# A change to a kernel

A Trainium2 kernel in Tile for eight cores. Each change is traced through the code before it is run; then its result is given, and at the end why.

## The inputs

From the reference program:

~~~python
kernel_name = 'mk_prb_d1_jaxref_r8_58dbd1'
~~~

The reference program's inputs, by name, type and shape, before any split over the cores:

~~~text
L0_attn_x: bfloat16 [16, 512, 128]
L0_attn_ln_g: bfloat16 [128]
L0_attn_ln_b: bfloat16 [128]
L0_attn_Wq: bfloat16 [128, 128]
L0_attn_bq: bfloat16 [128]
L0_attn_Wk: bfloat16 [128, 128]
L0_attn_bk: bfloat16 [128]
L0_attn_Wv: bfloat16 [128, 128]
L0_attn_bv: bfloat16 [128]
L0_ffn_router_w: bfloat16 [8, 128]
L0_ffn_expert_bias: bfloat16 [8]
L0_ffn_w1: bfloat16 [8, 256, 128]
L0_ffn_w3: bfloat16 [8, 256, 128]
L0_ffn_w2: bfloat16 [8, 128, 256]
L0_ffn_sw1: bfloat16 [2, 256, 128]
L0_ffn_sw3: bfloat16 [2, 256, 128]
L0_ffn_sw2: bfloat16 [2, 128, 256]
~~~

## The kernel

This version passes the check below. Lines that stand in the diff are not repeated here, as marked.

~~~python
import ml_dtypes
import numpy as np
from concourse import mybir
import concourse.bass as bass
F32 = mybir.dt.float32
BF = mybir.dt.bfloat16
I32 = mybir.dt.int32
U32 = mybir.dt.uint32
AF = mybir.ActivationFunctionType
ALU = mybir.AluOpType
AX = mybir.AxisListType
EPS = 1e-5
SAFE_BOUND = 64.0
def input_shard_spec():
    return {"L0_attn_x": (("core_a", "core_b", "hbm"), None, None)}
def _consts():
    p = np.arange(128)
    ident = np.eye(128)
    blockones = (p[:, None] // 8 == np.arange(16)[None, :]).astype(np.float64)
    sel = np.zeros((128, 64))
    for j in range(4):
        for c in range(9):
# ... lines 23 to 31 stand in the diff
    out = outs[0]
    x = ins["L0_attn_x"]
    bfc_np, fc_np = _consts()
    bfc_d = nc.inline_tensor(bfc_np, name="bf_consts")
    fc_d = nc.inline_tensor(fc_np, name="f_consts")
    cw_d = nc.dram_tensor("cw_dram", [8, 1024], BF)
    with tc.sbuf_pool(name="sb", bufs=1) as sb, tc.sbuf_pool(name="work", bufs=2) as wk, tc.sbuf_pool(
        name="pp", bufs=6
    ) as pp, tc.psum_pool(name="psS", bufs=2) as psS, tc.psum_pool(name="psB", bufs=1) as psB:
        x_sb = sb.tile([128, 2, 4, 128], BF, name="x_sb")
        for b in range(2):
# ... lines 43 to 69 stand in the diff
        bv = sb.tile([1, 128], BF, name="bv")
        nc.gpsimd.dma_start(out=bv[:], in_=ins["L0_attn_bv"][:].rearrange("(o p) -> o p", o=1))
        rw_n = sb.tile([8, 128], BF, name="rw_n")
        nc.gpsimd.dma_start(out=rw_n[:], in_=ins["L0_ffn_router_w"][:, :])
        eb = sb.tile([128, 8], BF, name="eb")
# ... lines 75 to 130 stand in the diff
            if k == 0:
                fps[b] = psB.tile([128, 4, 128], F32, name="fp", tag="f")
            u = order[k]
            for qt in range(4):
                nc.tensor.matmul(
                    fps[b][:, qt],
                    lhsT=gg[:, b, u, qt * 128 : qt * 128 + 128],
                    rhs=w2T[:, u % 2, u // 2],
                    start=(k == 0 and qt == 0),
                    stop=(k == 19),
                    skip_group_check=True,
                )
# ... lines 143 to 239 stand in the diff
                        np_[:, t, i],
                        lhsT=sq[:, i, t // 4, (t % 4) * 128 : (t % 4) * 128 + 128],
                        rhs=blk,
# ... lines 243 to 263 stand in the diff
            for b in range(2):
                for h in range(16):
                    j, g = h // 4, h % 4
                    r = slice(32 * j, 32 * j + 32)
                    for qp in range(2):
                        s2 = psS.tile([128, 2, 512], F32, name="s2", tag="S")
# ... lines 270 to 276 stand in the diff
            cmt = sb.tile([16, 2, 4, 128], BF, name="cmt")
            for b in range(2):
                cp = psB.tile([16, 4, 128], BF, name="cmp", tag="m0")
                for qt in range(4):
                    nc.tensor.transpose(cp[:, qt], cmb[:, b, qt], ident)
                nc.vector.tensor_copy(cmt[:, b], cp[:])
# ... lines 283 to 390 stand in the diff
~~~

## The check

Each version is built for the chip and then run in the instruction-level simulator with its race detector on. The run must end, and the outputs must be finite and agree with the reference within bounds. A version can fail by a data race, a semaphore race, a deadlock, NaN or inf, wrong values, a read of memory that it has not written, or a refusal by the build. The simulator fills memory that was never written with NaN and refuses most reads of bytes that still belong to an earlier tile. Tile gives a tile its slot at its first write; tiles of one tag take their slots in the order in which the code first writes them, while other ready work may be reordered; a deadlock over slots is found when the kernel is built.

## Change 1, to the kernel above

~~~diff
--- before.py
+++ after.py
@@ -23,9 +23,8 @@
             sel[32 * j + c, 16 * j + c] = 1.0
     bfc = np.concatenate([ident, blockones, sel], axis=1).astype(ml_dtypes.bfloat16)
     mk = (p[:, None] % 32 // 8 == np.arange(4)[None, :]).astype(np.float32)
-    on = (p[:, None] % 32 == 8 * ((np.arange(4)[None, :] + 1) % 4)).astype(np.float32)
     iota = np.tile(np.arange(8, dtype=np.float32)[None, :], (128, 1))
-    fc = np.concatenate([mk, on, 1.0 - on, iota, np.eye(128)], axis=1).astype(np.float32)
+    fc = np.concatenate([mk, iota, np.eye(128)], axis=1).astype(np.float32)
     return bfc, fc
 def kernel(tc, ins, outs):
     nc = tc.nc
@@ -43,27 +42,27 @@
             nc.sync.dma_start(out=x_sb[:, b], in_=x[b].rearrange("(p j) d -> p j d", p=128))
         bfc = sb.tile([128, 208], BF, name="bfc")
         nc.scalar.dma_start(out=bfc[:], in_=bfc_d[:, :])
-        fc = sb.tile([128, 148], F32, name="fc")
-        nc.scalar.dma_start(out=fc[:], in_=fc_d[:, :])
+        fc = sb.tile([128, 140], F32, name="fc")
         ident, blk, sel = bfc[:, 0:128], bfc[:, 128:144], bfc[:, 144:208]
-        identf = fc[:, 20:148]
+        kmask, iota8, identf = fc[:, 0:4], fc[:, 4:12], fc[:, 12:140]
         w1T = sb.tile([128, 20, 128], BF, name="w1T")
         w3T = sb.tile([128, 20, 128], BF, name="w3T")
         w2T = sb.tile([128, 2, 10, 128], BF, name="w2T")
         xrT = sb.tile([128, 2, 512], BF, name="xrT")
+        wqkv = sb.tile([128, 3, 128], BF, name="wqkv")
         def tload(dst, src):
             nc.sync.dma_start(out=dst, in_=src, transpose=True)
         tload(w1T[:, 16:20].rearrange("p t h -> p (t h)"), ins["L0_ffn_sw1"].rearrange("e h d -> (e h) d"))
         tload(w1T[:, 0:8].rearrange("p t h -> p (t h)"), ins["L0_ffn_w1"][0:4].rearrange("e h d -> (e h) d"))
+        nc.sync.dma_start(out=fc[:], in_=fc_d[:, :])
+        for i, n in enumerate(("L0_attn_Wq", "L0_attn_Wk", "L0_attn_Wv")):
+            nc.sync.dma_start(out=wqkv[:, i], in_=ins[n][:, :])
+        tload(w1T[:, 8:16].rearrange("p t h -> p (t h)"), ins["L0_ffn_w1"][4:8].rearrange("e h d -> (e h) d"))
         tload(xrT[:].rearrange("p b t -> p (b t)"), x.rearrange("b t d -> (b t) d"))
-        tload(w1T[:, 8:16].rearrange("p t h -> p (t h)"), ins["L0_ffn_w1"][4:8].rearrange("e h d -> (e h) d"))
         tload(w3T[:, 16:20].rearrange("p t h -> p (t h)"), ins["L0_ffn_sw3"].rearrange("e h d -> (e h) d"))
         tload(w3T[:, 0:16].rearrange("p t h -> p (t h)"), ins["L0_ffn_w3"].rearrange("e h d -> (e h) d"))
         tload(w2T[:, :, 8:10].rearrange("p a e d -> p a (e d)"), ins["L0_ffn_sw2"].rearrange("e d h -> (e d) h"))
         tload(w2T[:, :, 0:8].rearrange("p a e d -> p a (e d)"), ins["L0_ffn_w2"].rearrange("e d h -> (e d) h"))
-        wqkv = sb.tile([128, 3, 128], BF, name="wqkv")
-        for i, n in enumerate(("L0_attn_Wq", "L0_attn_Wk", "L0_attn_Wv")):
-            nc.scalar.dma_start(out=wqkv[:, i], in_=ins[n][:, :])
         vecs = sb.tile([128, 3], BF, name="vecs")
         for i, n in enumerate(("L0_attn_ln_g", "L0_attn_ln_b", "L0_attn_bq")):
             nc.gpsimd.dma_start(out=vecs[:, i : i + 1], in_=ins[n][:].rearrange("(p o) -> p o", o=1))
@@ -75,56 +74,65 @@
         nc.gpsimd.dma_start(
             out=eb[:], in_=ins["L0_ffn_expert_bias"][:].rearrange("(o p) -> o p", o=1).to_broadcast([128, 8])
         )
-        onesb = sb.tile([128, 128], BF, name="onesb")
-        nc.vector.memset(onesb[:], 1.0)
         epsc = sb.tile([128, 2], F32, name="epsc")
         nc.vector.memset(epsc[:, 0:1], EPS)
         nc.vector.memset(epsc[:, 1:2], EPS * EPS)
+        onesb = sb.tile([128, 128], BF, name="onesb")
+        nc.vector.memset(onesb[:], 1.0)
         vp = sb.tile([128, 2, 4, 16, 32], BF, name="vp")
         nc.gpsimd.memset(vp[:], 0.0)
         nc.gpsimd.memset(vp[:, :, :, :, 8:9], 1.0)
-        warm = sb.tile([128, 1], F32, name="warm")
-        nc.scalar.activation(warm[:], epsc[:, 0:1], AF.Sqrt)
+        warm = sb.tile([128, 2], F32, name="warm")
+        nc.scalar.activation(warm[:, 0:1], epsc[:, 0:1], AF.Sqrt)
         mv = sb.tile([128, 2, 4, 2], F32, name="mv")
         rs = sb.tile([128, 2, 2, 4], F32, name="rs")
         xn = sb.tile([128, 2, 4, 128], BF, name="xn")
         xb = sb.tile([128, 2, 4, 128], BF, name="xb")
         xnT = sb.tile([128, 2, 512], BF, name="xnT")
         xaT = sb.tile([128, 2, 512], BF, name="xaT")
-        def norm(b):
+        def stats(b):
+            sts = []
             for j in range(4):
-                st = wk.tile([128, 6], F32, name="st")
+                st = wk.tile([128, 6], F32, name="st%d" % j)
                 nc.vector.bn_stats(st[:], x_sb[:, b, j])
-                nc.vector.bn_aggr(mv[:, b, j], st[:])
+                sts.append(st)
+                if j:
+                    nc.vector.bn_aggr(mv[:, b, j - 1], sts[j - 1][:])
+            nc.vector.bn_aggr(mv[:, b, 3], sts[3][:])
             nc.scalar.activation(rs[:, b, 0], mv[:, b, :, 1], AF.Sqrt, bias=epsc[:, 0:1])
             nc.scalar.activation(rs[:, b, 1], mv[:, b, :, 1], AF.Sqrt, bias=epsc[:, 1:2], scale=1.0 + EPS)
-            nc.vector.reciprocal(rs[:, b], rs[:, b])
-            for kind, dst, dT in ((0, xn, xnT), (1, xb, xaT)):
-                tp = psB.tile([128, 512], BF, name="tp", tag="m%d" % kind)
-                for j in range(4):
-                    nc.vector.tensor_scalar(
-                        dst[:, b, j], x_sb[:, b, j], mv[:, b, j, 0:1], rs[:, b, kind, j : j + 1], ALU.subtract, ALU.mult
-                    )
-                    nc.tensor.transpose(tp[:, j * 128 : j * 128 + 128], dst[:, b, j], ident)
-                if kind == 0:
-                    nc.vector.tensor_copy(dT[:, b], tp[:])
-                else:
-                    nc.vector.tensor_scalar(dT[:, b], tp[:], vecs[:, 0:1], vecs[:, 1:2], ALU.mult, ALU.add)
-        sg = sb.tile([128, 2, 20, 512], BF, name="sg")
-        gg = sg
+        def norm_rows(b, kind):
+            dst = (xn, xb)[kind]
+            for j in range(4):
+                nc.vector.tensor_scalar(
+                    dst[:, b, j], x_sb[:, b, j], mv[:, b, j, 0:1], rs[:, b, kind, j : j + 1], ALU.subtract, ALU.mult
+                )
+        tps = {}
+        def norm_t(b, kind, tag):
+            tp = tps[b, kind] = psB.tile([128, 512], BF, name="tp", tag=tag)
+            for j in range(4):
+                nc.tensor.transpose(tp[:, j * 128 : j * 128 + 128], (xn, xb)[kind][:, b, j], ident)
+        def norm_evac(b, kind):
+            if kind == 0:
+                nc.vector.tensor_copy(xnT[:, b], tps[b, 0][:])
+            else:
+                nc.vector.tensor_scalar(xaT[:, b], tps[b, 1][:], vecs[:, 0:1], vecs[:, 1:2], ALU.mult, ALU.add)
+        gg = sb.tile([128, 2, 20, 512], BF, name="gg")
         order = [16, 17, 18, 19] + list(range(16))
-        def ffn_h1(b, pair):
+        xcw = sb.tile([128, 8, 2, 512], BF, name="xcw")
+        def ffn_h1(s):
+            b, pair = s // 10, s % 10
             hp = psS.tile([128, 2, 512], F32, name="hp", tag="S")
             u = order[2 * pair]
             for i in range(2):
                 nc.tensor.matmul(hp[:, i], lhsT=w1T[:, u + i], rhs=xnT[:, b], start=True, stop=True)
-            nc.scalar.activation(sg[:, b, u : u + 2], hp[:], AF.Silu)
-        xcw = sb.tile([128, 8, 2, 512], BF, name="xcw")
-        def ffn_h3(b, u):
-            h3 = psB.tile([128, 512], F32, name="h3", tag="h3")
+            nc.scalar.activation(gg[:, b, u : u + 2], hp[:], AF.Silu)
+        def ffn_h3(b, k, tag="h3"):
+            u = order[k]
+            h3 = psB.tile([128, 512], F32, name="h3", tag=tag)
             rhs = xnT[:, b] if u >= 16 else xcw[:, u // 2, b]
             nc.tensor.matmul(h3[:], lhsT=w3T[:, u], rhs=rhs, start=True, stop=True)
-            nc.vector.tensor_tensor(gg[:, b, u], h3[:], sg[:, b, u], ALU.mult)
+            nc.vector.tensor_tensor(gg[:, b, u], h3[:], gg[:, b, u], ALU.mult)
         base = sb.tile([128, 2, 4, 128], F32, name="base")
         fps = {}
         def ffn_w2(b, k):
@@ -143,97 +151,107 @@
             if k == 19:
                 nc.vector.tensor_tensor(base[:, b], fps[b][:], x_sb[:, b], ALU.add)
         qT = sb.tile([128, 2, 512], BF, name="qT")
+        qx = sb.tile([128, 3, 2, 512], BF, name="qx")
         kT = sb.tile([128, 2, 512], BF, name="kT")
-        qg = sb.tile([128, 4, 2, 512], BF, name="qg")
         kg = sb.tile([128, 4, 2, 512], BF, name="kg")
-        def qkv(b):
-            pq = psB.tile([128, 512], F32, name="pq", tag="m0")
+        def QG(g, b, cols, r):
+            return qT[r, b, cols] if g == 0 else qx[r, g - 1, b, cols]
+        def q_part(b, tag):
+            pq = psB.tile([128, 512], F32, name="pq", tag=tag)
             nc.tensor.matmul(pq[:], lhsT=wqkv[:, 0], rhs=xaT[:, b], start=True, stop=True)
             nc.vector.tensor_scalar(qT[:, b], pq[:], vecs[:, 2:3], 8.0**-0.5, ALU.add, ALU.mult)
-            pk = psB.tile([128, 512], F32, name="pk", tag="m1")
+            for g in range(3):
+                nc.sync.dma_start(out=qx[:, g, b], in_=qT[:, b])
+        def k_part(b, tag):
+            pk = psB.tile([128, 512], F32, name="pk", tag=tag)
             nc.tensor.matmul(pk[:], lhsT=wqkv[:, 1], rhs=xaT[:, b], start=True, stop=True)
             nc.vector.tensor_copy(kT[:, b], pk[:])
-            pv = psB.tile([128, 4, 128], F32, name="pv", tag="m0")
+            for g in range(4):
+                nc.vector.tensor_scalar(kg[:, g, b], kT[:, b], kmask[:, g : g + 1], None, ALU.mult)
+        def v_part(b, tag):
+            pv = psB.tile([128, 4, 128], F32, name="pv", tag=tag)
             for kt in range(4):
                 nc.tensor.matmul(
                     pv[:, kt], lhsT=xaT[:, b, kt * 128 : kt * 128 + 128], rhs=wqkv[:, 2], start=True, stop=False
                 )
                 nc.tensor.matmul(pv[:, kt], lhsT=onesb[0:1, :], rhs=bv[:], start=False, stop=True)
             nc.vector.tensor_copy(vp[:, b, :, :, 0:8], pv[:].rearrange("p k (h d) -> p k h d", d=8))
-            for g in range(4):
-                nc.vector.tensor_scalar(
-                    kg[:, g, b], kT[:, b], fc[:, g : g + 1], fc[:, 4 + g : 5 + g], ALU.mult, ALU.add
-                )
-                nc.vector.tensor_scalar(qg[:, g, b], qT[:, b], fc[:, 8 + g : 9 + g], None, ALU.mult)
-        def router():
-            rp = psB.tile([128, 512], BF, name="rp", tag="m1")
+        bc = lambda ap, sh: ap.to_broadcast(sh)
+        rt = {}
+        def router_a(tag):
+            rp = psB.tile([128, 512], BF, name="rp", tag=tag)
             nc.tensor.transpose(rp[:, 0:8], rw_n[:], ident[0:8, 0:8])
-            rwT = sb.tile([128, 8], BF, name="rwT")
-            nc.vector.tensor_copy(rwT[:], rp[:, 0:8])
-            lp = psB.tile([128, 9, 8], F32, name="lp", tag="m1")
+            rt["rwT"] = sb.tile([128, 8], BF, name="rwT")
+            nc.vector.tensor_copy(rt["rwT"][:], rp[:, 0:8])
+        def router_b(tag):
+            rwT = rt["rwT"]
+            lp = psB.tile([128, 9, 8], F32, name="lp", tag=tag)
             for t in range(8):
                 lhs = xrT[:, t // 4].rearrange("d (p j) -> d j p", j=4)[:, t % 4]
                 nc.tensor.matmul(lp[:, t], lhsT=lhs, rhs=rwT[:], start=True, stop=True)
             nc.tensor.matmul(lp[:, 8], lhsT=onesb[:], rhs=rwT[:], start=True, stop=True)
-            bc = lambda ap, sh: ap.to_broadcast(sh)
             S = [128, 8, 8]
             srw = sb.tile([128, 8], F32, name="srw")
             nc.vector.tensor_copy(srw[:], lp[:, 8])
             lg = sb.tile(S, F32, name="lg")
-            t1 = sb.tile(S, F32, name="t1")
+            t1 = rt["t1"] = sb.tile(S, F32, name="t1")
             mu = mv[:].rearrange("p b j s -> p (b j) s")[:, :, 0:1]
             nc.vector.tensor_tensor(t1[:], bc(mu, S), bc(srw[:].unsqueeze(1), S), ALU.mult)
             nc.vector.tensor_tensor(lg[:], lp[:, 0:8], t1[:], ALU.subtract)
-            for b in range(2):
-                nc.vector.tensor_tensor(
-                    lg[:, 4 * b : 4 * b + 4],
-                    lg[:, 4 * b : 4 * b + 4],
-                    bc(rs[:, b, 0].unsqueeze(2), [128, 4, 8]),
-                    ALU.mult,
-                )
+            nc.vector.tensor_tensor(
+                lg[:].rearrange("p (b j) e -> p b j e", b=2),
+                lg[:].rearrange("p (b j) e -> p b j e", b=2),
+                bc(rs[:, :, 0].unsqueeze(3), [128, 2, 4, 8]),
+                ALU.mult,
+            )
             nc.vector.tensor_tensor(lg[:], lg[:], bc(eb[:].unsqueeze(1), S), ALU.add)
             mx = sb.tile(S, F32, name="mx")
             ix = sb.tile(S, U32, name="ix")
             for t in range(8):
                 nc.vector.max(mx[:, t], lg[:, t])
-                nc.vector.max_index(ix[:, t], mx[:, t], lg[:, t])
-            ixf = sb.tile([128, 8, 2], F32, name="ixf")
-            nc.vector.tensor_copy(ixf[:], ix[:, :, 0:2])
             df = sb.tile([128, 8], F32, name="df")
             nc.vector.tensor_tensor(df[:], mx[:, :, 0], mx[:, :, 1], ALU.subtract)
-            th = sb.tile([128, 8], F32, name="th")
+            th = rt["th"] = sb.tile([128, 8], F32, name="th")
             nc.scalar.activation(th[:], df[:], AF.Tanh, scale=0.5)
+            for t in range(8):
+                nc.vector.max_index(ix[:, t], mx[:, t], lg[:, t])
+            ixf = rt["ixf"] = sb.tile([128, 8, 2], F32, name="ixf")
+            nc.vector.tensor_copy(ixf[:], ix[:, :, 0:2])
+        def router_c(tag):
+            S = [128, 8, 8]
+            t1, th, ixf = rt["t1"], rt["th"], rt["ixf"]
             w12 = sb.tile([128, 2, 8], F32, name="w12")
+            cw = sb.tile(S, F32, name="cw")
+            cwb = sb.tile([128, 8, 8], BF, name="cwb")
+            iota = iota8.unsqueeze(1)
+            nc.vector.tensor_tensor(cw[:], bc(iota, S), bc(ixf[:, :, 0:1], S), ALU.is_equal)
+            nc.vector.tensor_tensor(t1[:], bc(iota, S), bc(ixf[:, :, 1:2], S), ALU.is_equal)
             nc.vector.tensor_scalar(w12[:, 0], th[:], 0.5, 0.5, ALU.mult, ALU.add)
             nc.vector.tensor_scalar(w12[:, 1], th[:], -0.5, 0.5, ALU.mult, ALU.add)
-            cw = sb.tile(S, F32, name="cw")
-            cwb = sb.tile(S, BF, name="cwb")
-            iota = fc[:, 12:20].unsqueeze(1)
-            for i, dst in ((0, cw), (1, t1)):
-                nc.vector.tensor_tensor(dst[:], bc(iota, S), bc(ixf[:, :, i : i + 1], S), ALU.is_equal)
-                nc.vector.tensor_tensor(dst[:], dst[:], bc(w12[:, i].unsqueeze(2), S), ALU.mult)
-            nc.vector.tensor_tensor(cwb[:], cw[:], t1[:], ALU.add)
-            cp = psB.tile([64, 128], BF, name="cp", tag="m1")
-            nc.tensor.transpose(cp[:], cwb[:].rearrange("p t e -> p (t e)"), ident)
+            nc.vector.tensor_tensor(cw[:], cw[:], bc(w12[:, 0].unsqueeze(2), S), ALU.mult)
+            nc.vector.tensor_tensor(t1[:], t1[:], bc(w12[:, 1].unsqueeze(2), S), ALU.mult)
+            nc.vector.tensor_tensor(cwb[:].rearrange("p e t -> p t e"), cw[:], t1[:], ALU.add)
+            cp = psB.tile([64, 128], BF, name="cp", tag=tag)
+            nc.tensor.transpose(cp[:], cwb[:].rearrange("p e t -> p (e t)"), ident)
             cs = sb.tile([64, 128], BF, name="cs")
             nc.vector.tensor_copy(cs[:], cp[:])
-            dv = cw_d[:, :].rearrange("e (t p) -> t e p", t=8)
-            for t in range(8):
-                nc.sync.dma_start(out=dv[t], in_=cs[8 * t : 8 * t + 8, :])
-            cwB = sb.tile([128, 8, 2, 512], BF, name="cwB")
+            nc.sync.dma_start(out=cw_d[:, :].rearrange("e (t p) -> (e t) p", t=8), in_=cs[:])
+            cwB = sb.tile([128, 2, 8, 512], BF, name="cwB")
             for b in range(2):
                 nc.sync.dma_start(
-                    out=cwB[:, :, b], in_=cw_d[:, 512 * b : 512 * b + 512].unsqueeze(0).to_broadcast([128, 8, 512])
+                    out=cwB[:, b], in_=cw_d[:, 512 * b : 512 * b + 512].unsqueeze(0).to_broadcast([128, 8, 512])
                 )
             for b in range(2):
                 for e in range(8):
-                    nc.gpsimd.tensor_tensor(xcw[:, e, b], xnT[:, b], cwB[:, e, b], ALU.mult)
+                    nc.gpsimd.tensor_tensor(xcw[:, e, b], xnT[:, b], cwB[:, b, e], ALU.mult)
         flag = sb.tile([1, 1], I32, name="flag")
-        def bound():
-            sq = sb.tile([128, 2, 2, 512], BF, name="sq")
-            nc.gpsimd.tensor_tensor(sq[:, 0], qT[:], qT[:], ALU.mult)
-            nc.gpsimd.tensor_tensor(sq[:, 1], kT[:], kT[:], ALU.mult)
-            np_ = psB.tile([128, 8, 2, 16], F32, name="np", tag="m0")
+        sq = sb.tile([128, 2, 2, 512], BF, name="sq")
+        bd = {}
+        def squares(b):
+            nc.gpsimd.tensor_tensor(sq[:, 0, b], qT[:, b], qT[:, b], ALU.mult)
+            nc.gpsimd.tensor_tensor(sq[:, 1, b], kT[:, b], kT[:, b], ALU.mult)
+        def bound_a(tag):
+            np_ = psB.tile([128, 8, 2, 16], F32, name="np", tag=tag)
             for t in range(8):
                 for i in range(2):
                     nc.tensor.matmul(
@@ -243,21 +261,22 @@
                         start=True,
                         stop=True,
                     )
-            nm = sb.tile([128, 32], F32, name="nm")
-            nc.vector.tensor_reduce(nm[:], np_[:].rearrange("p t i h -> p (i h) t"), op=ALU.max, axis=AX.X)
-            tp = psB.tile([32, 128], F32, name="nmT", tag="m0")
-            nc.tensor.transpose(tp[:], nm[:], identf)
-            cm = sb.tile([32, 1], F32, name="cm32")
-            nc.vector.tensor_reduce(cm[:], tp[:], op=ALU.max, axis=AX.X)
-            rp = psB.tile([1, 32], F32, name="rowp", tag="m0")
-            nc.tensor.matmul(rp[:], lhsT=cm[:], rhs=identf[0:32, 0:32], start=True, stop=True)
+            bd["nm"] = sb.tile([128, 32], F32, name="nm")
+            nc.vector.tensor_reduce(bd["nm"][:], np_[:].rearrange("p t i h -> p (i h) t"), op=ALU.max, axis=AX.X)
+        def bound_b(tag):
+            tp = psB.tile([32, 128], F32, name="nmT", tag=tag)
+            nc.tensor.transpose(tp[:], bd["nm"][:], identf)
+            bd["cm"] = sb.tile([32, 1], F32, name="cm32")
+            nc.vector.tensor_reduce(bd["cm"][:], tp[:], op=ALU.max, axis=AX.X)
+        def bound_c(tag):
+            rp = psB.tile([1, 32], F32, name="rowp", tag=tag)
+            nc.tensor.matmul(rp[:], lhsT=bd["cm"][:], rhs=identf[0:32, 0:32], start=True, stop=True)
             row = sb.tile([1, 32], F32, name="row")
             nc.vector.tensor_copy(row[:], rp[:])
             nc.vector.tensor_tensor(row[:, 0:16], row[:, 0:16], row[:, 16:32], ALU.mult)
             bm = sb.tile([1, 1], F32, name="bm")
             nc.vector.tensor_reduce(bm[:], row[:, 0:16], op=ALU.max, axis=AX.X)
-            nc.vector.tensor_scalar(bm[:], bm[:], SAFE_BOUND * SAFE_BOUND, None, ALU.is_le)
-            nc.vector.tensor_copy(flag[:], bm[:])
+            nc.vector.tensor_scalar(flag[:], bm[:], SAFE_BOUND * SAFE_BOUND, None, ALU.is_le)
         def true_max():
             cmx = sb.tile([128, 2, 4, 16], F32, name="cmx")
             cmb = sb.tile([128, 2, 4, 16], BF, name="cmb")
@@ -270,7 +289,7 @@
                         for i in range(2):
                             q0 = (2 * qp + i) * 128
                             nc.tensor.matmul(
-                                s2[:, i], lhsT=qg[r, g, b, q0 : q0 + 128], rhs=kg[r, g, b], start=True, stop=True
+                                s2[:, i], lhsT=QG(g, b, slice(q0, q0 + 128), r), rhs=kg[r, g, b], start=True, stop=True
                             )
                         nc.vector.tensor_reduce(cmx[:, b, 2 * qp : 2 * qp + 2, h], s2[:], op=ALU.max, axis=AX.X)
             nc.vector.tensor_scalar(cmb[:], cmx[:], -1.0, None, ALU.mult)
@@ -283,108 +302,188 @@
             for h in range(16):
                 j, g = h // 4, h % 4
                 r = 32 * j + 8 * ((g + 1) % 4)
+                rr = slice(r, r + 1)
+                qd = qT[rr] if g == 0 else qx[rr, g - 1]
                 nc.sync.dma_start(
-                    out=qg[r : r + 1, g].rearrange("p b t -> p (b t)"),
-                    in_=cmt[h : h + 1].rearrange("p b q t -> p (b q t)"),
+                    out=qd.rearrange("p b t -> p (b t)"), in_=cmt[h : h + 1].rearrange("p b q t -> p (b q t)")
+                )
+                nc.sync.dma_start(
+                    out=kg[rr, g].rearrange("p b (c t) -> p (b c) t", t=128),
+                    in_=onesb[rr, :].unsqueeze(1).to_broadcast([1, 8, 128]),
                 )
         outt = sb.tile([128, 2, 4, 4, 4, 8], BF, name="outt")
-        def attn(b, g, filler):
-            av = psB.tile([128, 512], F32, name="av", tag="m0")
-            for kt in range(4):
-                ps = []
-                for jp in range(2):
-                    s = psS.tile([128, 2, 512], F32, name="s", tag="S")
-                    for i in range(2):
-                        r = slice(32 * (2 * jp + i), 32 * (2 * jp + i) + 32)
-                        nc.tensor.matmul(
-                            s[:, i],
-                            lhsT=kg[r, g, b, kt * 128 : kt * 128 + 128],
-                            rhs=qg[r, g, b],
-                            start=True,
-                            stop=True,
-                        )
-                    p = pp.tile([128, 2, 512], BF, name="p")
-                    nc.scalar.activation(p[:], s[:], AF.Exp)
-                    ps.append(p)
-                for f in filler:
-                    if next(f, None) is None:
-                        pass
-                for j in range(4):
+        yall = sb.tile([128, 2, 4, 4, 4, 8], F32, name="yall")
+        ptiles, avt = {}, {}
+        tiles = [(b, qh, g, kp, jp) for b in range(2) for qh in range(2) for g in range(4) for kp in range(2) for jp in range(2)]
+        def scores(t):
+            b, qh, g, kp, jp = tiles[t]
+            s = psS.tile([128, 2, 2, 256], F32, name="s", tag="S")
+            for k2 in range(2):
+                for i in range(2):
+                    r = slice(32 * (2 * jp + i), 32 * (2 * jp + i) + 32)
+                    kt = 2 * kp + k2
                     nc.tensor.matmul(
-                        av[32 * j : 32 * j + 32, :],
+                        s[:, i, k2],
+                        lhsT=kg[r, g, b, kt * 128 : kt * 128 + 128],
+                        rhs=QG(g, b, slice(qh * 256, qh * 256 + 256), r),
+                        start=True,
+                        stop=True,
+                    )
+            p = ptiles[t] = pp.tile([128, 2, 2, 256], BF, name="p")
+            nc.scalar.activation(p[:], s[:], AF.Exp)
+        def weighted(t):
+            b, qh, g, kp, jp = tiles[t]
+            if kp == 0 and jp == 0:
+                avt[b, qh, g] = psB.tile([128, 512], F32, name="av", tag="m0")
+            av, p = avt[b, qh, g], ptiles.pop(t)
+            for k2 in range(2):
+                for i in range(2):
+                    j, kt = 2 * jp + i, 2 * kp + k2
+                    nc.tensor.matmul(
+                        av[32 * j : 32 * j + 32, 0:256],
                         lhsT=vp[:, b, kt, 4 * j + g],
-                        rhs=ps[j // 2][:, j % 2],
+                        rhs=p[:, i, k2],
                         start=(kt == 0),
                         stop=(kt == 3),
                         skip_group_check=True,
                     )
-            avs = wk.tile([128, 512], BF, name="avs")
-            nc.vector.tensor_copy(avs[:], av[:])
-            yp = psB.tile([128, 4, 4, 16], F32, name="yp", tag="m1")
-            for qt in range(4):
+            if kp == 1 and jp == 1:
+                avs = wk.tile([128, 256], BF, name="avs")
+                nc.vector.tensor_copy(avs[:], av[:, 0:256])
+                return lambda: finish(b, qh, g, avs)
+        def finish(b, qh, g, avs):
+            yp = psB.tile([128, 2, 4, 16], F32, name="yp", tag="m1")
+            for q in range(2):
                 nc.tensor.matmul(
-                    yp[:, qt].rearrange("p j c -> p (j c)"),
-                    lhsT=avs[:, qt * 128 : qt * 128 + 128],
+                    yp[:, q].rearrange("p j c -> p (j c)"),
+                    lhsT=avs[:, q * 128 : q * 128 + 128],
                     rhs=sel,
                     start=True,
                     stop=True,
                 )
-            rc = wk.tile([128, 4, 4], F32, name="rc")
+            rc = wk.tile([128, 2, 4], F32, name="rc")
             nc.vector.reciprocal(rc[:], yp[:, :, :, 8])
-            yn = wk.tile([128, 4, 4, 8], F32, name="yn%d" % g)
+            qs = slice(2 * qh, 2 * qh + 2)
             nc.vector.tensor_tensor(
-                yn[:], yp[:, :, :, 0:8], rc[:].unsqueeze(3).to_broadcast([128, 4, 4, 8]), ALU.mult
+                yall[:, b, qs, :, g], yp[:, :, :, 0:8], bc(rc[:].unsqueeze(3), [128, 2, 4, 8]), ALU.mult
             )
-            return yn
-        def attn_add(b, g, yn):
-            bs = base[:, b].rearrange("p q (j g d) -> p q j g d", j=4, g=4)
-            nc.vector.tensor_tensor(outt[:, b, :, :, g], yn[:], bs[:, :, :, g], ALU.add)
-        norm(0)
-        ffn_h1(0, 0)
-        ffn_h1(0, 1)
-        norm(1)
-        for pr in range(2, 5):
-            ffn_h1(0, pr)
-        qkv(0)
-        for pr in range(5, 10):
-            ffn_h1(0, pr)
-        qkv(1)
-        router()
-        bound()
-        for pr in range(10):
-            ffn_h1(1, pr)
-        for b in range(2):
-            for k in range(4):
-                ffn_h3(b, order[k])
-        v = nc.values_load(flag[0:1, 0:1], min_val=0, max_val=1)
-        with tc.If(v == 0):
-            true_max()
-        def fill(b):
-            for k in range(4, 20):
-                ffn_h3(b, order[k])
-                ffn_w2(b, k - 4)
-                yield 1
-            for k in range(16, 20):
-                ffn_w2(b, k)
-            yield 1
-        every = sb.tile([128, 2, 8, 512], BF, name="every")
-        f0, f1 = fill(0), fill(1)
-        for b in range(2):
-            pend = []
-            for g in range(4):
-                yn = attn(b, g, [f0, f1][b : b + 1] if g < 3 else [])
-                if g == 3:
-                    for _ in (f0, f1)[b]:
-                        pass
-                pend.append((g, yn))
-                attn_add(b, g, yn) if False else None
-                if g == 3:
-                    for gg_, yy in pend:
-                        attn_add(b, gg_, yy)
-            src = outt[:, b].rearrange("p q j g d -> p (q j g d)")
-            with tc.collective(replica_groups=[list(range(8))], shared_outs=[every[:, b]], sems=1, stream="s%d" % b) as cc:
+            if b == 1 and qh == 1 and g == 3:
+                last_add(3, 4)
+        def last_add(g0, g1):
+            qs = slice(2, 4)
+            merge = lambda ap: ap.rearrange("p q j g d -> p q j (g d)")[:, :, :, 8 * g0 : 8 * g1]
+            nc.vector.tensor_tensor(
+                merge(outt[:, 1, qs]),
+                merge(yall[:, 1, qs]),
+                merge(base[:, 1, qs].rearrange("p q (j g d) -> p q j g d", j=4, g=4)),
+                ALU.add,
+            )
+        every = sb.tile([128, 4, 8, 256], BF, name="every")
+        def send(c):
+            b, qh = c // 2, c % 2
+            qs = slice(2 * qh, 2 * qh + 2)
+            src = outt[:, b, qs].rearrange("p q j g d -> p (q j g d)")
+            if c < 3:
+                nc.vector.tensor_tensor(
+                    src,
+                    yall[:, b, qs].rearrange("p q j g d -> p (q j g d)"),
+                    base[:, b, qs].rearrange("p q d -> p (q d)"),
+                    ALU.add,
+                )
+            with tc.collective(replica_groups=[list(range(8))], shared_outs=[every[:, c]], sems=1, stream="s%d" % c) as cc:
                 (recv,) = cc.sems
-                inc = cc.remote_dma_broadcast_einops(every[:, b], src, remote_sem=recv, repeat="R p f -> S p R f")
-                cc.wait_inc(recv, inc, acquire=[every[:, b]])
-            ov = out.rearrange("(r b) (p f) d -> b p r (f d)", b=2, p=128)[b]
-            nc.sync.dma_start(out=ov, in_=every[:, b])
+                inc = cc.remote_dma_broadcast_einops(every[:, c], src, remote_sem=recv, repeat="R p f -> S p R f")
+                cc.wait_inc(recv, inc, acquire=[every[:, c]])
+            ov = out.rearrange("(r b) (p h f) d -> b h p r (f d)", b=2, p=128, h=2)[b, qh]
+            nc.sync.dma_start(out=ov, in_=every[:, c])
+        E = mybir.EngineType
+        with tc.manual_schedule(engines={E.PE, E.Activation, E.DVE}):
+            stats(0)
+            stats(1)
+            nc.scalar.activation(warm[:, 1:2], warm[:, 0:1], AF.Silu)
+            nc.vector.reciprocal(rs[:, 0], rs[:, 0])
+            norm_rows(0, 0)
+            norm_t(0, 0, "m0")
+            norm_evac(0, 0)
+            norm_rows(0, 1)
+            ffn_h1(0)
+            ffn_h1(1)
+            norm_t(0, 1, "m1")
+            norm_evac(0, 1)
+            nc.vector.reciprocal(rs[:, 1], rs[:, 1])
+            norm_rows(1, 1)
+            ffn_h1(2)
+            q_part(0, "m0")
+            k_part(0, "h3")
+            squares(0)
+            norm_t(1, 1, "f")
+            norm_evac(1, 1)
+            ffn_h1(3)
+            norm_rows(1, 0)
+            ffn_h1(4)
+            q_part(1, "m0")
+            k_part(1, "m1")
+            squares(1)
+            ffn_h1(5)
+            norm_t(1, 0, "h3")
+            norm_evac(1, 0)
+            ffn_h1(6)
+            v_part(0, "f")
+            ffn_h1(7)
+            router_a("m1")
+            v_part(1, "m0")
+            ffn_h1(8)
+            ffn_h1(9)
+            bound_a("h3")
+            ffn_h1(10)
+            router_b("f")
+            ffn_h1(11)
+            bound_b("m1")
+            ffn_h1(12)
+            bound_c("m0")
+            ffn_h1(13)
+            ffn_h1(14)
+            router_c("m1")
+            for s in range(15, 20):
+                ffn_h1(s)
+            ffn_h3(0, 0, "h3")
+            ffn_h3(0, 1, "f")
+            ffn_h3(0, 2, "m0")
+            nc.scalar.activation(warm[:, 1:2], warm[:, 0:1], AF.Exp)
+            v = nc.values_load(flag[0:1, 0:1], min_val=0, max_val=1)
+            with tc.If(v == 0):
+                true_max()
+            def fill():
+                for b in range(2):
+                    for k in range(20):
+                        if (b, k) >= (0, 3):
+                            ffn_h3(b, k)
+                        if k >= 4:
+                            ffn_w2(b, k - 4)
+                        if (b, k) >= (0, 3):
+                            yield 1
+                    for k in range(16, 20):
+                        ffn_w2(b, k)
+                        if k % 2:
+                            yield 1
+            NF, filler, done, fin, sent = 41, fill(), 0, [], 0
+            for t in range(len(tiles) + 2):
+                if t < len(tiles):
+                    scores(t)
+                if t >= 2:
+                    f = weighted(t - 2)
+                    for w in fin:
+                        w()
+                    fin = [f] if f else []
+                while done < min(NF, (t + 1) * NF / 60):
+                    next(filler, None)
+                    done += 1
+                for c, ready in ((0, 36), (1, 38), (2, 61)):
+                    if t == ready:
+                        send(c)
+            for _ in filler:
+                pass
+            last_add(0, 3)
+            for w in fin:
+                w()
+            send(3)
~~~

### Trace

1. Hunks in order.
 - Constants: `on` and `1.0 - on` go; `fc` becomes [128, 140] and moves to the sync queue.
 - Loads: `wqkv` moves to sync, between transposes.
 - Norm: split into `stats`, `norm_rows`, `norm_t`, `norm_evac`; tags m0, m1, h3, f.
 - FFN: `sg` merges into `gg`.
 - QKV: `qg` becomes `qT` plus `qx`; `kg` is only masked.
 - Router and bound: cut into pieces; `flag` is written directly.
 - True max: writes into `qT`/`qx` and ones into `kg`.
 - Attention: 64 score tiles, half-row `av` and `yp`, `yall`, four collectives.
 - Order: `tc.manual_schedule` over PE, Activation and DVE.

2. Constants. Columns are 4 + 8 + 128 = 140, and the views are 0:4, 4:12, 12:140. `bfc` is 128 + 16 + 64 = 208, unchanged. Old columns 4 to 11 have no remaining reader: `kg` uses `kmask`, the router uses `iota8`, the bound uses `identf`.

3. Are the scores right without the zeroed row in q? `kg` is `kT` times `kmask`, so of each 32 rows only the eight of group g are nonzero. The old row at 8*((g+1)%4) was 1 in k and 0 in q, contributing 0; now it is 0 in k and finite in q, also 0. In `true_max` both sides are overwritten by DMA: q gets minus the maximum, k gets ones. For h = 5, j = 1 and g = 1, so r = 32 + 16 = 48, outside group rows 40 to 47. The targets are `qx[48:49, 0]`, viewed [1, 1024], and `kg[48:49, 1]`, viewed [1, 8, 128] from a broadcast of `onesb`. Shapes agree, and g = 0 alone uses `qT`, so no other group sees that change. `qx` is filled by `nc.sync.dma_start(out=qx[:, g, b], in_=qT[:, b])` before any read.

4. Norm. The order for a batch is bn_stats 0, 1, aggr 0, bn_stats 2, aggr 1, bn_stats 3, aggr 2, aggr 3. At most two `st` tiles are alive at a write, so even one shared tag with two slots would suffice. `rs[:, 0]` is inverted before `norm_rows(0, 0)`, and `rs[:, 1]` before `norm_rows(1, 1)`; each reciprocal covers both kinds.

5. Could one-slot PSUM tags deadlock in the fixed order? Tag m0: tp(0,0), pq0, pq1, pv1, rowp, h3(0,2), then `cmp` under the If and `av`. m1: tp(0,1), pk1, rp, nmT, cp, yp. h3: pk0, tp(1,0), np, then h3 tiles. f: tp(1,1), pv0, lp, h3(0,1), fps. Each has its DVE reader emitted before the next writer, apart from `fps`, whose 20 steps finish before the next batch. In `fill`, `ffn_w2(0, 16..19)` precede b = 1, and `ffn_w2(1, 0)` comes later at k = 4. No cycle appears. Tag S has two slots of two banks, so 4 + 4 = 8 banks, exactly PSUM.

6. Does `gg` in place hold? Silu writes `gg[:, b, u:u+2]`, then `tensor_tensor(gg, h3, gg)` reads and writes the same addresses with one PSUM input, followed by `ffn_w2` four steps later. `ffn_h1(10)` reads `xnT[:, 1]` after `norm_evac(1, 0)` is emitted.

7. Router. `cw` is indexed t, e. The sum goes out through "p e t -> p t e", so transposed row is 8e + t. The DRAM view "(e t) p" has row step 128 and covers [64, 128], matching `cs`. Column 128t + p with t = 4b + j matches `xnT` column 128j + p. `cwB[:, b]` is [128, 8, 512] and is read as `cwB[:, b, e]`. The single `lg` multiply has three free dimensions, 2, 4, 8, with broadcast step 0 in the last: within the three-dimensional pattern the Trainium skill gives a two-tensor DVE instruction.

8. Bound. `squares(b)` fills both halves of `sq` before `bound_a`. `np_`, `nmT` and `rowp` keep their old shapes. The is_le result is 1.0 or 0.0 computed in fp32 and written as I32, both exact.

9. Scores. `s` is [128, 2, 2, 256] F32: i picks a 2 KiB bank and k2 half of it. Row tile 2*jp + i always goes to bank i of its `s` tile, so the two row tiles of one `s` tile never share one. The second start clears bits, not data, as the Trainium skill says of `first_mm`; the first half was a complete matmul. Reuse of the slot waits for the Exp.

10. Weighted sums. For t = 0, j = 0 and 1 take kt = 0, 1; t = 1 does j = 2, 3; t = 2 and 3 add kt = 2, 3. Each j owns one 32-partition quadrant, so its start clears only its own bits. The copy reads columns 0:256, all written. `yp` writes 64 columns for each of two q, all read columns covered. With weights two tiles behind, three `p` tiles are alive out of six slots.

11. Are the sends late enough? `fill` yields 17 + 2 + 20 + 2 = 41 = NF. `base[:, 0]` needs 19 steps: (t+1)*41/60 > 18 gives t = 26. Tile 15 is weighted at t = 17 and finished at 18; send(0) is at 36. Tile 31 is finished at 34; send(1) at 38. Tile 47 is finished at 50, and step 41 comes at t = 58; send(2) at 61. For the last chunk, g = 2 ends with tile 59, finished at t = 62, before `last_add(0, 3)`; g = 3 is finished after the loop and calls `last_add(3, 4)`. So `outt[:, 1, 2:4]` is complete before send(3). `merge` leaves 2, 4, 24 or 8: three free dimensions.

12. Output. Token 4p + 2h + f puts q = 2h + f, matching `qs`. `every[:, c]` is [128, 8, 256], as is `ov`. Each chunk owns disjoint bytes and its own semaphore, with `acquire=[every[:, c]]` before the store.

13. Space. Largest are `gg` 40 KiB, `xcw`, `cwB`, `every` 16 KiB each, `pp` 12 KiB, `vp` and `kg` 8 KiB each; the total is near 175 KiB against about 208 KiB. It fits.

14. Whether an If and collectives may stand inside `tc.manual_schedule` is not decided by printed lines; every value they read is emitted earlier, so no cycle shows. The riskiest new access is `send(2)` reading `base[:, 1]`, closed by `while done < min(NF, (t + 1) * NF / 60)`, which finishes it at t = 58. The forecast is a pass, with the residual risk in the manual order.

Verdict before the run: it passes the check (chance of passing: 76 in 100).

### Result

The version passed the check.

## Why change 1 passed

A near version read memory that it had not written, or went out of bounds:

~~~text
concourse.bass_interp.WorkerFailure: Worker process crashed during simulation: 1 (exit code 1), 2 (exit code 1), 3 (exit code 1), 4 (exit code 1), 5 (exit code 1), 6 (exit code 1), 7 (exit code 1), 8 (exit code 1)
Worker 1 raised RuntimeError: Attempt to read data for sbuf tensor base_160 (id: 30) accessed memory that's uninitialized
(The other workers' errors are in this exception's `raised`, and on stderr.)
~~~

From that version to this one:

~~~diff
--- before.py
+++ after.py
@@ -368,11 +368,15 @@
                 yall[:, b, qs, :, g], yp[:, :, :, 0:8], bc(rc[:].unsqueeze(3), [128, 2, 4, 8]), ALU.mult
             )
-            if b == 1 and qh == 1:
-                nc.vector.tensor_tensor(
-                    outt[:, b, qs, :, g],
-                    yall[:, b, qs, :, g],
-                    base[:, b, qs].rearrange("p q (j g d) -> p q j g d", j=4, g=4)[:, :, :, g],
-                    ALU.add,
-                )
+            if b == 1 and qh == 1 and g == 3:
+                last_add(3, 4)
+        def last_add(g0, g1):
+            qs = slice(2, 4)
+            merge = lambda ap: ap.rearrange("p q j g d -> p q j (g d)")[:, :, :, 8 * g0 : 8 * g1]
+            nc.vector.tensor_tensor(
+                merge(outt[:, 1, qs]),
+                merge(yall[:, 1, qs]),
+                merge(base[:, 1, qs].rearrange("p q (j g d) -> p q j g d", j=4, g=4)),
+                ALU.add,
+            )
         every = sb.tile([128, 4, 8, 256], BF, name="every")
         def send(c):
@@ -475,10 +479,11 @@
                     next(filler, None)
                     done += 1
-                for c, ready in ((0, 36), (1, 38), (2, 62)):
+                for c, ready in ((0, 36), (1, 38), (2, 61)):
                     if t == ready:
                         send(c)
+            for _ in filler:
+                pass
+            last_add(0, 3)
             for w in fin:
                 w()
-            for _ in filler:
-                pass
             send(3)
~~~

It could most easily have broken on `base[:, 1]`. That half is written only by `if k == 19: nc.vector.tensor_tensor(base[:, b], ...)`, inside the last of the 41 `filler` steps. The loop condition `done < min(NF, (t + 1) * NF / 60)` reaches that step at t = 58, after `w()` has run for that t.

The near version added each group of the last quarter inside `finish`. Group g = 0 is tiles 48 to 51: tile 51 is weighted at t = 53 and finished at t = 54, four trips before `base[:, 1]` is written. Group 1, tiles 52 to 55, finishes at t = 58, still ahead of the write. DVE is under `tc.manual_schedule`, so the code order puts the read first. The message names `base_160` as uninitialized. It names no instruction; in the code order the g = 0 add is the first to read `base[:, 1]`.

Both versions write each normalised group to `yall`; this one puts off the adds of `base`. It drains `for _ in filler`, then calls `last_add(0, 3)`; `finish` adds only g = 3, run from `fin` after the loop. `send(2)` at t = 61 also follows t = 58. The rule that a never-written read fails comes from the check's text and the message.

On a chip. No chip run of this version is shown, and a pass in the simulator leaves that open.

The trace in hindsight. The forecast was right. Step 11 decided it: 41 fill steps, the last at t = 58, and the final adds after the loop. It tied `base[:, 1]` to t = 58 and cleared `send(2)`, but for `last_add` it checked only that `yall` was complete and did not state that reading `base` in `finish` at t = 54 would fail; step 14 named `send(2)` as riskiest.

Step 6 is false in "followed by `ffn_w2` four steps later": for k = 17, 18 and 19 the gap is 3, 3 and 2 steps; the order still holds.

The pass settles step 14's open doubt: the builder accepts an If and collectives inside `tc.manual_schedule`.

To carry over. When work is spread over a manually ordered loop, compute the trip that writes each result and compare it with the trip of every reader, including epilogues deferred by one trip.
